# A change to a kernel

A Trainium2 kernel in Tile. Each change is traced through the code before it is run; then its result is given, and at the end why.

## The inputs

The reference program's inputs, by name, type and shape:

~~~text
x: float32 [64, 128, 256]
ctx_1024: float32 [64, 128, 256]
mask_BxSxS2_ik1: int32 [64, 128, 128]
L0_attn_W_attn: float32 [256, 768]
L0_attn_b_attn: float32 [768]
L0_attn_W_proj: float32 [256, 256]
L0_attn_b_proj: float32 [256]
L0_attn_bias_table: float32 [32, 16]
L0_xattn_Wq: float32 [256, 256]
L0_xattn_Wk: float32 [256, 256]
L0_xattn_Wv: float32 [256, 256]
L0_xattn_Wo: float32 [256, 256]
L0_ffn_w_gate: float32 [704, 256]
L0_ffn_w_up: float32 [704, 256]
L0_ffn_w_down: float32 [256, 704]
~~~

## The kernel

This version passes the check below.

~~~python
import math
from contextlib import ExitStack
import concourse.bass as bass
import concourse.tile as tile
from concourse import mybir
from concourse.masks import make_identity
from concourse._compat import with_exitstack
F32 = mybir.dt.float32
BF16 = mybir.dt.bfloat16
I32 = mybir.dt.int32
AF = mybir.ActivationFunctionType
ALU = mybir.AluOpType
AX = mybir.AxisListType
P = 128
NB, T, C = 64, 128, 256
H, DK = 16, 16
NHG, NHR = 4, 4
NBUCKET = 32
FF = 704
QB = 16
GB = 4
GT = GB * T
NEG = -(2.0**100)
EPS = 1e-5
BELOW_ONE = 1.0 - 2.0**-24
ROUND_C = 1.5 * 2.0**22
EXP_BITS = 0x7F800000
WB = 88
NKD = 6
@with_exitstack
def kernel_body(
    ctx: ExitStack,
    tc: tile.TileContext,
    x, cx, mask, wq1, wk1, wv1, bq1, bk1, bv1, wp1, bp1, table, onehot, flip,
    wq2, wk2, kone, wv2, wo2, w_gate, w_up, w_down, out,
):
    nc = tc.nc
    PSUM = bass.MemoryType.PSUM
    const = ctx.enter_context(tc.tile_pool(name="const", bufs=1))
    ps_mm = ctx.enter_context(tc.tile_pool(name="ps_mm", bufs=4, space=PSUM))
    ps_sc = ctx.enter_context(tc.tile_pool(name="ps_sc", bufs=4, space=PSUM))
    def mm_tile(name):
        return ps_mm.tile([P, 512], F32, tag="mm", name=name)
    ident = const.tile([P, P], F32, name="ident")
    make_identity(nc, ident)
    ident_b = const.tile([P, P], BF16, name="ident_b")
    nc.vector.tensor_copy(ident_b, ident)
    eps_t = const.tile([P, 1], F32, name="eps_t")
    nc.vector.memset(eps_t, EPS)
    def load_w(src, name):
        t = const.tile([P, src.shape[0] // P, src.shape[1]], F32, name=name)
        nc.sync.dma_start(t, src.rearrange("(c p) n -> p c n", p=P))
        return t
    def load_rows(src, name):
        t = const.tile([P, src.shape[1]], F32, name=name)
        nc.sync.dma_start(t, src.to_broadcast([P, src.shape[1]]))
        return t
    def load_flat(src, name):
        t = const.tile(list(src.shape), F32, name=name)
        nc.sync.dma_start(t, src)
        return t
    wk2_sb, wv2_sb = load_w(wk2, "wk2_sb"), load_w(wv2, "wv2_sb")
    wq1_sb, wk1_sb, wv1_sb = load_w(wq1, "wq1_sb"), load_w(wk1, "wk1_sb"), load_w(wv1, "wv1_sb")
    wp1_sb = load_w(wp1, "wp1_sb")
    wq2_sb, wo2_sb = load_w(wq2, "wq2_sb"), load_w(wo2, "wo2_sb")
    bq1_sb, bk1_sb, kone_sb = load_flat(bq1, "bq1_sb"), load_flat(bk1, "bk1_sb"), load_flat(kone, "kone_sb")
    bv1_sb, bp1_sb = load_rows(bv1, "bv1_sb"), load_rows(bp1, "bp1_sb")
    NPAD = 3
    pads = []
    for i in range(NPAD):
        t = const.tile([P, NHG, P], F32, name=f"pad{i}")
        nc.gpsimd.memset(t, 0.0)
        pads.append(t)
    def fp4(pool, dst, src, rows, n, tag, nm):
        nb = n // QB
        amax = pool.tile([P, nb], F32, tag=f"{tag}_amax", name=f"amax_{nm}")[:rows]
        rec = pool.tile([P, nb], F32, tag=f"{tag}_rec", name=f"rec_{nm}")[:rows]
        xn = pool.tile([P, n], F32, tag=f"{tag}_xn", name=f"xn_{nm}")[:rows]
        st = pool.tile([P, n], F32, tag=f"{tag}_st", name=f"st_{nm}")[:rows]
        def blk(ap):
            return ap.rearrange("p (b k) -> p b k", k=QB)
        def bcast(ap):
            return ap.unsqueeze(2).to_broadcast([rows, nb, QB])
        nc.vector.tensor_reduce(amax, blk(src), AX.X, ALU.max, apply_absolute_value=True)
        nc.vector.tensor_scalar(amax, amax, 1.0 / 6.0, 1e-12, ALU.mult, ALU.max)
        nc.vector.reciprocal(rec, amax)
        nc.vector.tensor_tensor(blk(xn), blk(src), bcast(rec), ALU.mult)
        nc.vector.tensor_scalar(xn, xn, BELOW_ONE, None, ALU.mult)
        nc.vector.tensor_scalar(xn.bitcast(I32), xn.bitcast(I32), 1, None, ALU.bitwise_or)
        nc.vector.tensor_scalar(st.bitcast(I32), xn.bitcast(I32), EXP_BITS, None, ALU.bitwise_and)
        nc.vector.tensor_scalar(st, st, 1.0, ROUND_C, ALU.max, ALU.mult)
        nc.vector.tensor_tensor(xn, xn, st, ALU.add)
        nc.gpsimd.tensor_tensor(xn, xn, st, ALU.subtract)
        nc.gpsimd.tensor_tensor(blk(dst), blk(xn), bcast(amax), ALU.mult)
    wgu = const.tile([P, 2, 2, FF], F32, name="wgu")
    wd = const.tile([P, NKD, C], F32, name="wd")
    bias_q = const.tile([P, NHR, NHG, T], F32, name="bias_q")
    bias_k = const.tile([P, NHR, NHG, T], F32, name="bias_k")
    with tc.tile_pool(name="bprep", bufs=1) as bp, tc.tile_pool(
        name="bdram", bufs=1, space=bass.MemoryType.DRAM
    ) as bd:
        tab_sb = bp.tile([NBUCKET + 1, H], F32, name="tab_sb")
        nc.scalar.dma_start(tab_sb, table)
        oh_sb = bp.tile([NBUCKET + 1, 2, 256], F32, name="oh_sb")
        nc.scalar.dma_start(oh_sb, onehot)
        flip_sb = bp.tile([P, P], F32, name="flip_sb")
        nc.scalar.dma_start(flip_sb, flip)
        line = mm_tile("line")
        nc.tensor.matmul(line[:H, :], tab_sb, oh_sb.rearrange("b o j -> b (o j)"), start=True, stop=True)
        line_sb = bp.tile([H, 2, 256], F32, name="line_sb")
        nc.vector.tensor_copy(line_sb.rearrange("h o j -> h (o j)"), line[:H, :])
        line_d = bd.tile([H, 2, 256], F32, name="line_d")
        nc.sync.dma_start(line_d, line_sb)
        for o, dst in ((0, bias_q), (1, bias_k)):
            rev = bp.tile([P, NHR, NHG, T], F32, name=f"rev{o}")
            for r in range(NHR):
                src = bass.AP(
                    tensor=line_d.tensor,
                    offset=line_d.offset + r * 512 + o * 256,
                    ap=[[1, P], [NHR * 512, NHG], [1, T]],
                )
                nc.sync.dma_start(rev[:, r], src)
            for r in range(NHR):
                fp = mm_tile(f"fl{o}{r}")
                nc.tensor.matmul(fp, flip_sb, rev[:, r].rearrange("p g t -> p (g t)"), start=True, stop=True)
                nc.scalar.copy(dst[:, r].rearrange("p g t -> p (g t)"), fp)
    with tc.tile_pool(name="wprep", bufs=1) as wpool:
        for m, src in ((0, w_gate), (1, w_up)):
            wn = wpool.tile([P, 8, C], F32, tag="wn", name=f"wn{m}")
            wf = wn.rearrange("p a k -> p (a k)")
            nc.scalar.dma_start(wn[:WB], src.rearrange("(a p) k -> p a k", p=WB))
            fp4(wpool, wf[:WB], wf[:WB], WB, 8 * C, "w", f"w{m}")
            for a in range(8):
                tp = mm_tile(f"wt{m}{a}")
                for k in range(2):
                    nc.tensor.transpose(tp[:, k * P : k * P + WB], wn[:WB, a, k * P : (k + 1) * P], ident[:WB, :WB])
                nc.scalar.copy(
                    wgu[:, :, m, a * WB : (a + 1) * WB],
                    tp[:, : 2 * P].rearrange("p (k n) -> p k n", k=2)[:, :, :WB],
                )
        wn = wpool.tile([P, 2, FF], F32, tag="wn", name="wnd")
        wf = wn.rearrange("p a k -> p (a k)")
        nc.scalar.dma_start(wn, w_down.rearrange("(a p) k -> p a k", p=P))
        fp4(wpool, wf, wf, P, 2 * FF, "w", "wd")
        for kt in range(NKD):
            kn = min(P, FF - kt * P)
            tp = mm_tile(f"wdt{kt}")
            for a in range(2):
                nc.tensor.transpose(tp[:kn, a * P : (a + 1) * P], wn[:, a, kt * P : kt * P + kn], ident)
            nc.scalar.copy(wd[:kn, kt, :], tp[:kn, :C])
    io = ctx.enter_context(tc.tile_pool(name="io", bufs=2))
    act = ctx.enter_context(tc.tile_pool(name="act", bufs=1))
    qk = ctx.enter_context(tc.tile_pool(name="qk", bufs=2))
    att = ctx.enter_context(tc.tile_pool(name="att", bufs=2))
    ff = ctx.enter_context(tc.tile_pool(name="ff", bufs=1))
    small = ctx.enter_context(tc.tile_pool(name="small", bufs=4))
    n_pad = [0]
    def layernorm(src, nm):
        st = small.tile([P, GB, 6], F32, tag="bn", name=f"bn_{nm}")
        mv = small.tile([P, GB, 2], F32, tag="mv", name=f"mv_{nm}")
        for b in range(GB):
            nc.vector.bn_stats(st[:, b], src[:, b])
            nc.vector.bn_aggr(mv[:, b], st[:, b])
        rs = small.tile([P, GB], F32, tag="rs", name=f"rs_{nm}")
        nc.scalar.activation(rs, mv[:, :, 1], AF.Sqrt, bias=eps_t)
        nc.vector.reciprocal(rs, rs)
        xn = act.tile([P, GB, C], F32, tag="xn", name=f"ln_{nm}")
        for b in range(GB):
            nc.vector.tensor_scalar(
                xn[:, b], src[:, b], mv[:, b, 0:1], rs[:, b : b + 1], ALU.subtract, ALU.mult
            )
        return xn
    def transposed(src, tag, nm):
        dst = act.tile([P, 2, GT], F32, tag=tag, name=f"tr_{nm}")
        for c in range(2):
            tp = mm_tile(f"tp_{nm}_{c}")
            for b in range(GB):
                nc.tensor.transpose(tp[:, b * T : (b + 1) * T], src[:, b, c * P : (c + 1) * P], ident)
            nc.scalar.copy(dst[:, c], tp)
        return dst
    def heads_t(srcT, w, tag, nm, bias=None, scale=None):
        dst = qk.tile([P, NHG, GT], F32, tag=tag, name=f"{tag}_{nm}")
        for g in range(NHG):
            pp = mm_tile(f"pp_{tag}_{nm}_{g}")
            for c in range(2):
                nc.tensor.matmul(pp, w[:, c, g * P : (g + 1) * P], srcT[:, c], start=(c == 0), stop=(c == 1))
            if bias is None:
                nc.scalar.mul(dst[:, g], pp, scale)
            elif scale is None:
                nc.scalar.activation(dst[:, g], pp, AF.Identity, bias=bias[:, g : g + 1])
            else:
                nc.vector.tensor_scalar(dst[:, g], pp, bias[:, g : g + 1], scale, ALU.add, ALU.mult)
        return dst
    def values(srcT, w, nm, bias=None):
        dst = qk.tile([P, GB, H, DK + 1], F32, tag="v", name=f"v_{nm}")
        nc.gpsimd.memset(dst[:, :, :, DK : DK + 1], 1.0)
        for b in range(GB):
            vp = mm_tile(f"vp_{nm}_{b}")
            for c in range(2):
                nc.tensor.matmul(vp[:, :C], srcT[:, c, b * T : (b + 1) * T], w[:, c], start=(c == 0), stop=(c == 1))
            v3 = vp[:, :C].rearrange("p (h d) -> p h d", d=DK)
            if bias is None:
                nc.scalar.copy(dst[:, b, :, :DK], v3)
            else:
                nc.vector.tensor_tensor(
                    dst[:, b, :, :DK], v3, bias.rearrange("p (h d) -> p h d", d=DK), ALU.add
                )
        return dst
    def scores(lhs, rhs, b, nm, nmask=None, transposed_out=False, rhs_local=False):
        cols = slice(b * T, (b + 1) * T)
        banks = [ps_sc.tile([P, NHG, T], F32, tag="sc", name=f"sc_{nm}_{r}") for r in range(NHR)]
        for g in range(NHG):
            for r in range(NHR):
                rows = slice(32 * r, 32 * r + 32)
                nc.tensor.matmul(
                    banks[r][:, g],
                    lhs[rows, g, cols],
                    rhs[rows, g, :] if rhs_local else rhs[rows, g, cols],
                    start=(nmask is None or g == 0),
                    stop=(nmask is None),
                    skip_group_check=nmask is not None,
                )
        if nmask is not None:
            for r in range(NHR):
                m, i4 = nmask[:, b], ident_b
                l, rr = (m, i4) if transposed_out else (i4, m)
                nc.tensor.matmul(
                    banks[r],
                    l,
                    rr.unsqueeze(1).to_broadcast([P, NHG, T]),
                    start=False,
                    stop=True,
                    skip_group_check=True,
                )
        return banks
    def attention(b, qT, kT, v, nm, nmask=None):
        pad = pads[n_pad[0] % NPAD]
        n_pad[0] += 1
        banks = scores(qT, kT, b, f"{nm}a", nmask)
        for r in range(NHR):
            src = banks[r]
            if nmask is None:
                src = att.tile([P, NHG, T], F32, tag="sb", name=f"sb_{nm}_{r}")
                nc.vector.tensor_tensor(src, banks[r], bias_q[:, r], ALU.add)
            nc.vector.tensor_reduce(pad[:, :, 32 * r : 32 * r + 1], src, AX.X, ALU.max, negate=True)
        pt = mm_tile(f"pt_{nm}")
        for g in range(NHG):
            nc.tensor.transpose(pt[:, g * T : (g + 1) * T], pad[:, g], ident)
        qa = att.tile([P, NHG, T], F32, tag="qa", name=f"qa_{nm}")
        nc.vector.tensor_tensor(
            qa, pt.rearrange("p (g t) -> p g t", g=NHG), qT[:, :, b * T : (b + 1) * T], ALU.add
        )
        banks = scores(kT, qa, b, f"{nm}b", nmask, transposed_out=True, rhs_local=True)
        pr = att.tile([P, NHR, NHG, T], F32, tag="pr", name=f"pr_{nm}")
        for r in range(NHR):
            src = banks[r]
            if nmask is None:
                src = pr[:, r]
                nc.vector.tensor_tensor(src, banks[r], bias_k[:, r], ALU.add)
            nc.scalar.activation(pr[:, r], src, AF.Exp)
        yp = mm_tile(f"yp_{nm}")
        y3 = yp[:, : H * (DK + 1)].rearrange("p (h d) -> p h d", d=DK + 1)
        for g in range(NHG):
            for r in range(NHR):
                h = 4 * g + r
                nc.tensor.matmul(y3[:, h], pr[:, r, g], v[:, b, h], start=True, stop=True)
        rden = small.tile([P, H], F32, tag="rden", name=f"rden_{nm}")
        nc.vector.reciprocal(rden, y3[:, :, DK])
        y = att.tile([P, C], F32, tag="y", name=f"y_{nm}")
        nc.vector.tensor_tensor(
            y.rearrange("p (h d) -> p h d", d=DK),
            y3[:, :, :DK],
            rden.unsqueeze(2).to_broadcast([P, H, DK]),
            ALU.mult,
        )
        return y
    def project(y, w, resid, dst, nm):
        tp = mm_tile(f"yt_{nm}")
        for c in range(2):
            nc.tensor.transpose(tp[:, c * P : (c + 1) * P], y[:, c * P : (c + 1) * P], ident)
        yT = att.tile([P, 2, T], F32, tag="yT", name=f"yT_{nm}")
        nc.scalar.copy(yT.rearrange("p c t -> p (c t)"), tp[:, :C])
        po = mm_tile(f"po_{nm}")
        for c in range(2):
            nc.tensor.matmul(po[:, :C], yT[:, c], w[:, c], start=(c == 0), stop=(c == 1))
        nc.vector.tensor_tensor(dst, po[:, :C], resid, ALU.add)
    for gi in range(NB // GB):
        bs = slice(gi * GB, (gi + 1) * GB)
        xg = io.tile([P, GB, C], F32, tag="xg", name=f"xg{gi}")
        nc.sync.dma_start(xg, x[bs].rearrange("b t d -> t b d"))
        cg = io.tile([P, GB, C], F32, tag="cg", name=f"cg{gi}")
        nc.sync.dma_start(cg, cx[bs].rearrange("b t d -> t b d"))
        mg = io.tile([P, GB, T], I32, tag="mg", name=f"mg{gi}")
        nc.sync.dma_start(mg, mask[bs].rearrange("b t s -> t b s"))
        lnT = transposed(layernorm(xg, f"a{gi}"), "lnT", f"a{gi}")
        qT = heads_t(lnT, wq1_sb, "qT", f"a{gi}", bq1_sb, 1.0 / math.sqrt(DK))
        kT = heads_t(lnT, wk1_sb, "kT", f"a{gi}", bk1_sb)
        v = values(lnT, wv1_sb, f"a{gi}", bv1_sb)
        xb = act.tile([P, GB, C], F32, tag="xb", name=f"xb{gi}")
        nc.gpsimd.tensor_tensor(xb, xg, bp1_sb.unsqueeze(1).to_broadcast([P, GB, C]), ALU.add)
        x1 = act.tile([P, GB, C], F32, tag="x1", name=f"x1_{gi}")
        for b in range(GB):
            y = attention(b, qT, kT, v, f"a{gi}_{b}")
            project(y, wp1_sb, xb[:, b], x1[:, b], f"a{gi}_{b}")
        nm = act.tile([P, GB, T], BF16, tag="nm", name=f"nm{gi}")
        nc.vector.tensor_scalar(nm, mg, 0.0, NEG, ALU.is_equal, ALU.mult)
        cT = transposed(cg, "cT", f"c{gi}")
        kT = heads_t(cT, wk2_sb, "kT", f"c{gi}", kone_sb)
        v = values(cT, wv2_sb, f"c{gi}")
        lnT = transposed(layernorm(x1, f"c{gi}"), "lnT", f"d{gi}")
        qT = heads_t(lnT, wq2_sb, "qT", f"c{gi}", scale=1.0 / math.sqrt(DK))
        x2 = act.tile([P, GB, C], F32, tag="x2", name=f"x2_{gi}")
        for b in range(GB):
            y = attention(b, qT, kT, v, f"c{gi}_{b}", nm)
            project(y, wo2_sb, x1[:, b], x2[:, b], f"c{gi}_{b}")
        ln = layernorm(x2, f"f{gi}")
        lnf = ln.rearrange("p b d -> p (b d)")
        fp4(ff, lnf, lnf, P, GB * C, "q", f"x{gi}")
        xT = transposed(ln, "lnT", f"f{gi}")
        og = io.tile([P, GB, C], F32, tag="og", name=f"og{gi}")
        for b in range(GB):
            cols = slice(b * T, (b + 1) * T)
            hf = ff.tile([P, FF], F32, tag="hf", name=f"hf{gi}_{b}", bufs=2)
            for half in range(2):
                nn = slice(half * (FF // 2), (half + 1) * (FF // 2))
                gp = mm_tile(f"gp{gi}_{b}_{half}")
                up = mm_tile(f"up{gi}_{b}_{half}")
                for m, dst in ((0, gp), (1, up)):
                    for c in range(2):
                        nc.tensor.matmul(
                            dst[:, : FF // 2], xT[:, c, cols], wgu[:, c, m, nn], start=(c == 0), stop=(c == 1)
                        )
                nc.scalar.activation(hf[:, nn], gp[:, : FF // 2], AF.Silu)
                nc.vector.tensor_tensor(hf[:, nn], up[:, : FF // 2], hf[:, nn], ALU.mult)
            fp4(ff, hf, hf, P, FF, "q", f"h{gi}_{b}")
            hT = ff.tile([P, NKD, T], F32, tag="hT", name=f"hT{gi}_{b}")
            for k0, k1 in ((0, 4), (4, NKD)):
                tp = mm_tile(f"ht{gi}_{b}_{k0}")
                for kt in range(k0, k1):
                    kn = min(P, FF - kt * P)
                    nc.tensor.transpose(
                        tp[:kn, (kt - k0) * T : (kt - k0 + 1) * T], hf[:, kt * P : kt * P + kn], ident
                    )
                if k0 == 0:
                    nc.scalar.copy(hT[:, 0:4].rearrange("p k t -> p (k t)"), tp)
                else:
                    nc.scalar.copy(hT[:, 4], tp[:, :T])
                    nc.scalar.copy(hT[:64, 5], tp[:64, T : 2 * T])
            po = mm_tile(f"dp{gi}_{b}")
            for kt in range(NKD):
                kn = min(P, FF - kt * P)
                nc.tensor.matmul(po[:, :C], hT[:kn, kt], wd[:kn, kt], start=(kt == 0), stop=(kt == NKD - 1))
            nc.vector.tensor_tensor(og[:, b], po[:, :C], x2[:, b], ALU.add)
        nc.scalar.dma_start(out[bs].rearrange("b t d -> t b d"), og)
def _buckets():
    import numpy as np
    max_exact = NBUCKET // 2
    hot = np.zeros((NBUCKET + 1, 255), np.float32)
    for j in range(255):
        d = j - 127
        if d < 0:
            hot[NBUCKET, j] = 1.0
            continue
        b = d
        if d >= max_exact:
            b = max_exact + int(math.log(d / max_exact) / math.log(128 / max_exact) * (NBUCKET - max_exact))
        hot[min(b, NBUCKET - 1), j] = 1.0
    both = np.zeros((NBUCKET + 1, 2, 256), np.float32)
    both[:, 0, :255] = hot[:, ::-1]
    both[:, 1, :255] = hot
    return both
def _padded_heads(w):
    import numpy as np
    o = np.zeros(w.shape[:-1] + (NHG, NHR, 32), w.dtype)
    o[..., 1 : 1 + DK] = w.reshape(w.shape[:-1] + (NHG, NHR, DK))
    return o
def _layout(i):
    import numpy as np
    wa, ba = i["L0_attn_W_attn"], i["L0_attn_b_attn"]
    def cols(w):
        return _padded_heads(w).reshape(w.shape[0], NHG * P)
    def rows(b, one=False):
        o = _padded_heads(b)
        if one:
            o[..., 0] = 1.0
        return np.ascontiguousarray(o.reshape(NHG, P).T)
    table = np.full((NBUCKET + 1, H), NEG, np.float32)
    table[:NBUCKET] = i["L0_attn_bias_table"]
    zero = np.zeros((C,), np.float32)
    return {
        "x": i["x"],
        "cx": i["ctx_1024"],
        "mask": i["mask_BxSxS2_ik1"],
        "wq1": cols(wa[:, :C]),
        "wk1": cols(wa[:, C : 2 * C]),
        "wv1": wa[:, 2 * C :],
        "bq1": rows(ba[:C]),
        "bk1": rows(ba[C : 2 * C], one=True),
        "bv1": ba[2 * C :].reshape(1, C),
        "wp1": i["L0_attn_W_proj"],
        "bp1": i["L0_attn_b_proj"].reshape(1, C),
        "table": table,
        "onehot": _buckets(),
        "flip": np.eye(P, dtype=np.float32)[::-1],
        "wq2": cols(i["L0_xattn_Wq"].T),
        "wk2": cols(i["L0_xattn_Wk"].T),
        "kone": rows(zero, one=True),
        "wv2": i["L0_xattn_Wv"].T,
        "wo2": i["L0_xattn_Wo"].T,
        "w_gate": i["L0_ffn_w_gate"],
        "w_up": i["L0_ffn_w_up"],
        "w_down": i["L0_ffn_w_down"],
    }
def kernel(**inputs):
    import numpy as _np
    import concourse.bacc as _bacc
    from concourse.bass_utils import run_bass_kernel_spmd as _run
    nc = _bacc.Bacc("TRN2", target_bir_lowering=False, num_devices=1)
    arrays, args = {}, []
    for name, a in _layout({k: _np.asarray(v) for k, v in inputs.items()}).items():
        a = _np.ascontiguousarray(a)
        arrays[f"in_{name}_dram"] = a
        args.append(nc.dram_tensor(f"in_{name}_dram", a.shape, mybir.dt.from_np(a.dtype), kind="ExternalInput").ap())
    args.append(nc.dram_tensor("out_0_dram", (NB, T, C), F32, kind="ExternalOutput").ap())
    with tile.TileContext(nc) as tc:
        kernel_body(tc, *args)
    r = _run(nc, [arrays], core_ids=[0])
    return r.results[0]["out_0_dram"]
~~~

## The check

Each version is built for the chip and then run in the instruction-level simulator with its race detector on. The run must end, and the outputs must be finite and agree with the reference within bounds. A version can fail by a data race, a semaphore race, a deadlock, NaN or inf, wrong values, a read of memory that it has not written, or a refusal by the build. The simulator fills memory that was never written with NaN and refuses most reads of bytes that still belong to an earlier tile. Tile gives a tile its slot at its first write; tiles of one tag take their slots in the order in which the code first writes them, while other ready work may be reordered; a deadlock over slots is found when the kernel is built.

## Change 1, to the kernel above

~~~diff
--- before.py
+++ after.py
@@ -18,7 +18,7 @@
 NBUCKET = 32
 FF = 704
 QB = 16
-GB = 4
+GB = 2
 GT = GB * T
 NEG = -(2.0**100)
 EPS = 1e-5
@@ -149,10 +149,10 @@
                 nc.tensor.transpose(tp[:kn, a * P : (a + 1) * P], wn[:, a, kt * P : kt * P + kn], ident)
             nc.scalar.copy(wd[:kn, kt, :], tp[:kn, :C])
     io = ctx.enter_context(tc.tile_pool(name="io", bufs=2))
-    act = ctx.enter_context(tc.tile_pool(name="act", bufs=1))
-    qk = ctx.enter_context(tc.tile_pool(name="qk", bufs=2))
+    act = ctx.enter_context(tc.tile_pool(name="act", bufs=2))
+    qk = ctx.enter_context(tc.tile_pool(name="qk", bufs=3))
     att = ctx.enter_context(tc.tile_pool(name="att", bufs=2))
-    ff = ctx.enter_context(tc.tile_pool(name="ff", bufs=1))
+    ff = ctx.enter_context(tc.tile_pool(name="ff", bufs=2))
     small = ctx.enter_context(tc.tile_pool(name="small", bufs=4))
     n_pad = [0]
     def layernorm(src, nm):
@@ -176,12 +176,12 @@
             tp = mm_tile(f"tp_{nm}_{c}")
             for b in range(GB):
                 nc.tensor.transpose(tp[:, b * T : (b + 1) * T], src[:, b, c * P : (c + 1) * P], ident)
-            nc.scalar.copy(dst[:, c], tp)
+            nc.scalar.copy(dst[:, c], tp[:, :GT])
         return dst
     def heads_t(srcT, w, tag, nm, bias=None, scale=None):
         dst = qk.tile([P, NHG, GT], F32, tag=tag, name=f"{tag}_{nm}")
         for g in range(NHG):
-            pp = mm_tile(f"pp_{tag}_{nm}_{g}")
+            pp = mm_tile(f"pp_{tag}_{nm}_{g}")[:, :GT]
             for c in range(2):
                 nc.tensor.matmul(pp, w[:, c, g * P : (g + 1) * P], srcT[:, c], start=(c == 0), stop=(c == 1))
             if bias is None:
@@ -233,94 +233,106 @@
                     skip_group_check=True,
                 )
         return banks
-    def attention(b, qT, kT, v, nm, nmask=None):
-        pad = pads[n_pad[0] % NPAD]
-        n_pad[0] += 1
-        banks = scores(qT, kT, b, f"{nm}a", nmask)
-        for r in range(NHR):
-            src = banks[r]
-            if nmask is None:
-                src = att.tile([P, NHG, T], F32, tag="sb", name=f"sb_{nm}_{r}")
-                nc.vector.tensor_tensor(src, banks[r], bias_q[:, r], ALU.add)
-            nc.vector.tensor_reduce(pad[:, :, 32 * r : 32 * r + 1], src, AX.X, ALU.max, negate=True)
-        pt = mm_tile(f"pt_{nm}")
-        for g in range(NHG):
-            nc.tensor.transpose(pt[:, g * T : (g + 1) * T], pad[:, g], ident)
-        qa = att.tile([P, NHG, T], F32, tag="qa", name=f"qa_{nm}")
-        nc.vector.tensor_tensor(
-            qa, pt.rearrange("p (g t) -> p g t", g=NHG), qT[:, :, b * T : (b + 1) * T], ALU.add
-        )
-        banks = scores(kT, qa, b, f"{nm}b", nmask, transposed_out=True, rhs_local=True)
-        pr = att.tile([P, NHR, NHG, T], F32, tag="pr", name=f"pr_{nm}")
-        for r in range(NHR):
-            src = banks[r]
-            if nmask is None:
-                src = pr[:, r]
-                nc.vector.tensor_tensor(src, banks[r], bias_k[:, r], ALU.add)
-            nc.scalar.activation(pr[:, r], src, AF.Exp)
-        yp = mm_tile(f"yp_{nm}")
-        y3 = yp[:, : H * (DK + 1)].rearrange("p (h d) -> p h d", d=DK + 1)
-        for g in range(NHG):
-            for r in range(NHR):
-                h = 4 * g + r
-                nc.tensor.matmul(y3[:, h], pr[:, r, g], v[:, b, h], start=True, stop=True)
-        rden = small.tile([P, H], F32, tag="rden", name=f"rden_{nm}")
-        nc.vector.reciprocal(rden, y3[:, :, DK])
-        y = att.tile([P, C], F32, tag="y", name=f"y_{nm}")
-        nc.vector.tensor_tensor(
-            y.rearrange("p (h d) -> p h d", d=DK),
-            y3[:, :, :DK],
-            rden.unsqueeze(2).to_broadcast([P, H, DK]),
-            ALU.mult,
-        )
-        return y
-    def project(y, w, resid, dst, nm):
-        tp = mm_tile(f"yt_{nm}")
-        for c in range(2):
-            nc.tensor.transpose(tp[:, c * P : (c + 1) * P], y[:, c * P : (c + 1) * P], ident)
-        yT = att.tile([P, 2, T], F32, tag="yT", name=f"yT_{nm}")
-        nc.scalar.copy(yT.rearrange("p c t -> p (c t)"), tp[:, :C])
-        po = mm_tile(f"po_{nm}")
-        for c in range(2):
-            nc.tensor.matmul(po[:, :C], yT[:, c], w[:, c], start=(c == 0), stop=(c == 1))
-        nc.vector.tensor_tensor(dst, po[:, :C], resid, ALU.add)
-    for gi in range(NB // GB):
+    class Attention:
+        def __init__(self, b, qT, kT, v, w, resid, dst, nm, nmask=None):
+            self.b, self.qT, self.kT, self.v, self.nm, self.nmask = b, qT, kT, v, nm, nmask
+            self.w, self.resid, self.dst = w, resid, dst
+        def maxima(self):
+            self.pad = pads[n_pad[0] % NPAD]
+            n_pad[0] += 1
+            banks = scores(self.qT, self.kT, self.b, f"{self.nm}a", self.nmask)
+            for r in range(NHR):
+                src = banks[r]
+                if self.nmask is None:
+                    src = att.tile([P, NHG, T], F32, tag="sb", name=f"sb_{self.nm}_{r}")
+                    nc.vector.tensor_tensor(src, banks[r], bias_q[:, r], ALU.add)
+                nc.vector.tensor_reduce(self.pad[:, :, 32 * r : 32 * r + 1], src, AX.X, ALU.max, negate=True)
+        def exps(self):
+            pt = mm_tile(f"pt_{self.nm}")
+            for g in range(NHG):
+                nc.tensor.transpose(pt[:, g * T : (g + 1) * T], self.pad[:, g], ident)
+            qa = att.tile([P, NHG, T], F32, tag="qa", name=f"qa_{self.nm}")
+            nc.vector.tensor_tensor(
+                qa,
+                pt.rearrange("p (g t) -> p g t", g=NHG),
+                self.qT[:, :, self.b * T : (self.b + 1) * T],
+                ALU.add,
+            )
+            banks = scores(self.kT, qa, self.b, f"{self.nm}b", self.nmask, transposed_out=True, rhs_local=True)
+            self.pr = att.tile([P, NHR, NHG, T], F32, tag="pr", name=f"pr_{self.nm}")
+            for r in range(NHR):
+                src = banks[r]
+                if self.nmask is None:
+                    src = self.pr[:, r]
+                    nc.vector.tensor_tensor(src, banks[r], bias_k[:, r], ALU.add)
+                nc.scalar.activation(self.pr[:, r], src, AF.Exp)
+        def output(self):
+            yp = mm_tile(f"yp_{self.nm}")
+            y3 = yp[:, : H * (DK + 1)].rearrange("p (h d) -> p h d", d=DK + 1)
+            for g in range(NHG):
+                for r in range(NHR):
+                    h = 4 * g + r
+                    nc.tensor.matmul(y3[:, h], self.pr[:, r, g], self.v[:, self.b, h], start=True, stop=True)
+            rden = small.tile([P, H], F32, tag="rden", name=f"rden_{self.nm}")
+            nc.vector.reciprocal(rden, y3[:, :, DK])
+            y = att.tile([P, C], F32, tag="y", name=f"y_{self.nm}")
+            nc.vector.tensor_tensor(
+                y.rearrange("p (h d) -> p h d", d=DK),
+                y3[:, :, :DK],
+                rden.unsqueeze(2).to_broadcast([P, H, DK]),
+                ALU.mult,
+            )
+            tp = mm_tile(f"yt_{self.nm}")
+            for c in range(2):
+                nc.tensor.transpose(tp[:, c * P : (c + 1) * P], y[:, c * P : (c + 1) * P], ident)
+            yT = att.tile([P, 2, T], F32, tag="yT", name=f"yT_{self.nm}")
+            nc.scalar.copy(yT.rearrange("p c t -> p (c t)"), tp[:, :C])
+            po = mm_tile(f"po_{self.nm}")
+            for c in range(2):
+                nc.tensor.matmul(po[:, :C], yT[:, c], self.w[:, c], start=(c == 0), stop=(c == 1))
+            nc.vector.tensor_tensor(self.dst, po[:, :C], self.resid, ALU.add)
+    NG = NB // GB
+    x1s, x2s = {}, {}
+    def self_units(gi):
         bs = slice(gi * GB, (gi + 1) * GB)
         xg = io.tile([P, GB, C], F32, tag="xg", name=f"xg{gi}")
         nc.sync.dma_start(xg, x[bs].rearrange("b t d -> t b d"))
-        cg = io.tile([P, GB, C], F32, tag="cg", name=f"cg{gi}")
-        nc.sync.dma_start(cg, cx[bs].rearrange("b t d -> t b d"))
-        mg = io.tile([P, GB, T], I32, tag="mg", name=f"mg{gi}")
-        nc.sync.dma_start(mg, mask[bs].rearrange("b t s -> t b s"))
         lnT = transposed(layernorm(xg, f"a{gi}"), "lnT", f"a{gi}")
         qT = heads_t(lnT, wq1_sb, "qT", f"a{gi}", bq1_sb, 1.0 / math.sqrt(DK))
         kT = heads_t(lnT, wk1_sb, "kT", f"a{gi}", bk1_sb)
         v = values(lnT, wv1_sb, f"a{gi}", bv1_sb)
         xb = act.tile([P, GB, C], F32, tag="xb", name=f"xb{gi}")
         nc.gpsimd.tensor_tensor(xb, xg, bp1_sb.unsqueeze(1).to_broadcast([P, GB, C]), ALU.add)
-        x1 = act.tile([P, GB, C], F32, tag="x1", name=f"x1_{gi}")
-        for b in range(GB):
-            y = attention(b, qT, kT, v, f"a{gi}_{b}")
-            project(y, wp1_sb, xb[:, b], x1[:, b], f"a{gi}_{b}")
+        x1 = x1s[gi] = act.tile([P, GB, C], F32, tag="x1", name=f"x1_{gi}")
+        return [Attention(b, qT, kT, v, wp1_sb, xb[:, b], x1[:, b], f"a{gi}_{b}") for b in range(GB)]
+    def cross_units(gi):
+        bs = slice(gi * GB, (gi + 1) * GB)
+        cg = io.tile([P, GB, C], F32, tag="cg", name=f"cg{gi}")
+        nc.sync.dma_start(cg, cx[bs].rearrange("b t d -> t b d"))
+        mg = io.tile([P, GB, T], I32, tag="mg", name=f"mg{gi}")
+        nc.sync.dma_start(mg, mask[bs].rearrange("b t s -> t b s"))
         nm = act.tile([P, GB, T], BF16, tag="nm", name=f"nm{gi}")
         nc.vector.tensor_scalar(nm, mg, 0.0, NEG, ALU.is_equal, ALU.mult)
         cT = transposed(cg, "cT", f"c{gi}")
         kT = heads_t(cT, wk2_sb, "kT", f"c{gi}", kone_sb)
         v = values(cT, wv2_sb, f"c{gi}")
+        x1 = x1s.pop(gi)
         lnT = transposed(layernorm(x1, f"c{gi}"), "lnT", f"d{gi}")
         qT = heads_t(lnT, wq2_sb, "qT", f"c{gi}", scale=1.0 / math.sqrt(DK))
-        x2 = act.tile([P, GB, C], F32, tag="x2", name=f"x2_{gi}")
-        for b in range(GB):
-            y = attention(b, qT, kT, v, f"c{gi}_{b}", nm)
-            project(y, wo2_sb, x1[:, b], x2[:, b], f"c{gi}_{b}")
+        x2 = x2s[gi] = act.tile([P, GB, C], F32, tag="x2", name=f"x2_{gi}")
+        return [Attention(b, qT, kT, v, wo2_sb, x1[:, b], x2[:, b], f"c{gi}_{b}", nm) for b in range(GB)]
+    def ffn(gi):
+        bs = slice(gi * GB, (gi + 1) * GB)
+        x2 = x2s.pop(gi)
         ln = layernorm(x2, f"f{gi}")
         lnf = ln.rearrange("p b d -> p (b d)")
         fp4(ff, lnf, lnf, P, GB * C, "q", f"x{gi}")
-        xT = transposed(ln, "lnT", f"f{gi}")
-        og = io.tile([P, GB, C], F32, tag="og", name=f"og{gi}")
+        yield
+        xT = transposed(ln, "fT", f"f{gi}")
+        hfs = []
         for b in range(GB):
             cols = slice(b * T, (b + 1) * T)
-            hf = ff.tile([P, FF], F32, tag="hf", name=f"hf{gi}_{b}", bufs=2)
+            hf = ff.tile([P, FF], F32, tag="hf", name=f"hf{gi}_{b}", bufs=3)
             for half in range(2):
                 nn = slice(half * (FF // 2), (half + 1) * (FF // 2))
                 gp = mm_tile(f"gp{gi}_{b}_{half}")
@@ -332,7 +344,14 @@
                         )
                 nc.scalar.activation(hf[:, nn], gp[:, : FF // 2], AF.Silu)
                 nc.vector.tensor_tensor(hf[:, nn], up[:, : FF // 2], hf[:, nn], ALU.mult)
-            fp4(ff, hf, hf, P, FF, "q", f"h{gi}_{b}")
+            hfs.append(hf)
+        yield
+        for b in range(GB):
+            fp4(ff, hfs[b], hfs[b], P, FF, "q", f"h{gi}_{b}")
+        yield
+        og = io.tile([P, GB, C], F32, tag="og", name=f"og{gi}")
+        for b in range(GB):
+            hf = hfs[b]
             hT = ff.tile([P, NKD, T], F32, tag="hT", name=f"hT{gi}_{b}")
             for k0, k1 in ((0, 4), (4, NKD)):
                 tp = mm_tile(f"ht{gi}_{b}_{k0}")
@@ -352,6 +371,50 @@
                 nc.tensor.matmul(po[:, :C], hT[:kn, kt], wd[:kn, kt], start=(kt == 0), stop=(kt == NKD - 1))
             nc.vector.tensor_tensor(og[:, b], po[:, :C], x2[:, b], ALU.add)
         nc.scalar.dma_start(out[bs].rearrange("b t d -> t b d"), og)
+    def units():
+        for m in range(NG + 1):
+            mine = self_units(m) if m < NG else [None] * GB
+            theirs = None
+            for b in range(GB):
+                if mine[b] is not None:
+                    yield mine[b]
+                if m >= 1:
+                    if theirs is None:
+                        theirs = cross_units(m - 1)
+                    yield theirs[b]
+    AHEAD = 2
+    feed = units()
+    flight = []
+    running = []
+    started = 0
+    n_out = 0
+    done = False
+    while not done or flight or running or started < NG:
+        due = [u for u in flight if u.stage == 2]
+        ready = [u for u in flight if u.stage == 1]
+        if ready and (done or len(ready) >= AHEAD):
+            ready[0].exps()
+            ready[0].stage = 2
+        for u in due:
+            u.output()
+            flight.remove(u)
+            n_out += 1
+        if running:
+            for f in list(running):
+                if next(f, True) is True:
+                    running.remove(f)
+        else:
+            if started < NG and started in x2s and not any(u.dst.name == x2s[started].name for u in flight):
+                running.append(ffn(started))
+                started += 1
+        if not done:
+            u = next(feed, None)
+            if u is None:
+                done = True
+            else:
+                u.maxima()
+                u.stage = 1
+                flight.append(u)
 def _buckets():
     import numpy as np
     max_exact = NBUCKET // 2
~~~

### Trace

1. The diff, hunk by hunk.
- `GB` goes from 4 to 2, so GT = 256 and NB // GB = 32 groups.
- Pools: `act` 1 to 2 bufs, `qk` 2 to 3, `ff` 1 to 2. PSUM is unchanged: tag "mm" has 4 banks, "sc" 4.
- `transposed` and `heads_t` slice the mm tile to `:GT`.
- `attention` and `project` become class `Attention` with `maxima`, `exps`, `output`.
- The group body splits into `self_units`, `cross_units` and generator `ffn` (three yields; new tag "fT"; "hf" with bufs=3).
- `units()` interleaves self and cross units. The driver loop orders stages with `AHEAD = 2`.

2. Shapes. `tp[:, :GT]` is 256 columns and the two transposes fill exactly those. `pp` is [P, 256], and `srcT[:, c]` is 256 wide. `dst` in `values` is [P, 2, 16, 17]. Each matmul output stays within one 2 KiB bank. Operand memories are as before: the Pool instructions read only SBUF.

3. Space, bytes per partition:
- const: weights 24576, rows 2048, pads 6144, wgu 11264, wd 6144, biases 16384, identities 768, small ones; about 67.5 K.
- io 14336; act 14848 x 2 = 29696; qk 10368 x 3 = 31104; att 28672.
- ff 8448 + 6144 + 11968 = 26560; small about 600.
- Sum about 198400, against about 208 KiB. It fits by more than 5 KiB.

4. Driver, first trips. `due` and `ready` are computed at the top, so a unit fed at trip k gets `exps` at k+2 and `output` at k+3.
- Trip 1 feeds s0_0; trip 2 feeds s0_1.
- Trip 3: exps s0_0, feed s1_0.
- Trip 4: exps s0_1, output s0_0, then `next(feed)` calls `cross_units(0)` and feeds c0_0.
- Trip 5: exps s1_0, output s0_1, feed s1_1.
- Trip 6 feeds c0_1; trip 7 feeds s2_0; trip 8 calls `cross_units(1)`.

5. Pads: do three suffice? Pad n%3 is rewritten by unit n+3 at trip n+4 (u_n is fed at trip n+1). Its reader, exps of u_n, is at trip n+3, earlier in the code. The zero columns outside `32 * r` stay untouched. Closed.

6. Does `cross_units` read a complete x1? `layernorm(x1, ...)` reads `src[:, b]` for b = 0 and 1. At trip 4 only `self.dst` of s0_0, that is x1_0[:, 0], has been written. The write of x1_0[:, 1] is s0_1's `output`, at trip 5. The traced `bn_stats` therefore precedes the write in the code and has no producer; Tile would order the later write behind it as a WAR. For group 1, s1_1 is fed at trip 5 and output at trip 8, before that trip's feed. So only group 0 is wrong, but it is wrong on every schedule. This is a fault of the unwritten-read kind, seen in the simulator.

7. Something at build time would come before that, so slots are traced next. qT, kT (3 slots): self_units(2) at trip 7 needs a0's slot, last used at trip 4. cross_units(1) at trip 8 needs a1's, last used by exps at trip 7. v: cross_units(1) needs v_a1, last read by s1_1's output at trip 8, before the feed. x1_2 is first written at trip 10, while x1_0's last reader c0_1 outputs at trip 9. xb and nm close likewise. hf: a generator writes two, and generators do not overlap, so the third slot is spare.

8. x2, two slots, is the tile whose reader is paced differently. `ffn(0)` may start once c0_1 has been output, trip 9. The branch is `if running: ... else: ... running.append(ffn(started))`, so starting costs a trip of its own. The four `next` calls fall on trips 10, 11, 12, 13; the last ends the generator. The next start is trip 14. So ffn(n) starts at 9 + 5n and its last segment is at 13 + 5n. Groups are fed every four trips.

9. The first write of x2_{n+2} is output of its b=0 cross unit, at 15 + 4n. The last reader of x2_n is `nc.vector.tensor_tensor(og[:, b], po[:, :C], x2[:, b], ALU.add)`, at 13 + 5n.
- n = 0: write 15, last read 13. Good.
- n = 2: write 23, last read 23. Outputs run before `running` within a trip, so the write is already ahead in the code.
- n = 3: write 27, last read 28.
- n = 10: write 55, last read 63.
- n = 20: write 95, last read 113.
The lag grows by one trip per group.

10. Is a lag fatal by itself? At n = 3 the blocked write holds one "mm" bank, `po`, because that write is what reads it. Other ready work may be scheduled around it, so ffn(3) could finish in the remaining three banks. A small lag closes through reordering.

11. The larger lag: n = 10. Cross outputs at trips 55, 57, 59 and 61 write x2_12 (both halves) and x2_13 (both halves). x2_12 waits for x2_10's slot; x2_13 comes after it in tag order and needs x2_11's. Each of these outputs has its `po_` tile written by a matmul and held until the blocked add reads it. That is four "mm" tiles, all four banks. ffn(10)'s last segment, trip 63, needs new tiles `ht10_0_0` and `dp10_0` of the same tag, and tiles of one tag are first written in code order, so these cannot pass the four held ones. x2_10 is not released until `dp10` is read. The cycle is: po banks wait for the x2 slot, the x2 slot waits for ffn(10), ffn(10) waits for an mm bank. With 32 groups this is reached, whatever other work is reordered.

12. Is there an escape in the driver? `done` becomes true only after 128 units, about trip 129, long after trip 63. Nothing holds back the feed when ffn lags. The guard with `u.dst.name` only delays ffn further. Whether a sliced view offers `.name` is not shown in the printed lines.

13. Rest: the "fT" tag separates xT from "lnT", and xT is consumed in the next segment. The nmask accumulation group is unchanged: `start` at g == 0 in each bank, and the four row tiles write different banks. og, two slots, is used within one segment.

14. Weighing. Two faults are certain: group 0's layernorm reads x1_0[:, 1] before any write (simulator), and the five-trip ffn against four-trip groups exhausts x2 slots and then mm banks. The slot cycle is found when the kernel is built, before any instruction is simulated, so it is met first. The forecast is a deadlock, with the unwritten read as runner-up.

Verdict before the run: it deadlocks (chance of passing: 3 in 100).

### Result

The version deadlocked.

~~~text
DeadlockException: Deadlock detected!
Tile x2_8_5801 (needed by I-6159, InstTensorTensor from kernel.py::293) is waiting for a slot of tag 'x2' of pool 'act' (bufs=2); all of that tag's slots are held by x2_6_4519, x2_7_5154.
Tile nm11_7686 (needed by I-7687, InstTensorScalarPtr from kernel.py::315) is waiting for a slot of tag 'nm' of pool 'act' (bufs=2); all of that tag's slots are held by nm10_7009, nm9_6359.
Tile mg13_8966 (needed by I-8967, InstDMACopy from kernel.py::313) is waiting for a slot of tag 'mg' of pool 'io' (bufs=2); all of that tag's slots are held by mg11_7684, mg12_8319.
Tile xb12_7539 (needed by I-7540, InstTensorTensor from kernel.py::305) is waiting for a slot of tag 'xb' of pool 'act' (bufs=2); all of that tag's slots are held by xb10_6227, xb11_6904.
Tile cg12_8317 (needed by I-8318, InstDMACopy from kernel.py::311) is waiting for a slot of tag 'cg' of pool 'io' (bufs=2); all of that tag's slots are held by cg10_7005, cg11_7682.
Tile xg14_8753 (needed by I-8754, InstDMACopy from kernel.py::299) is waiting for a slot of tag 'xg' of pool 'io' (bufs=2); all of that tag's slots are held by xg12_7472, xg13_8119.
Tile v_c10_7037 (needed by I-7038, InstMemset from kernel.py::196) is waiting for a slot of tag 'v' of pool 'qk' (bufs=3); all of that tag's slots are held by v_a10_6217, v_a11_6894, v_c9_6387.
Tile x1_10_6229 (needed by I-6670, InstTensorTensor from kernel.py::293) is waiting for a slot of tag 'x1' of pool 'act' (bufs=2); all of that tag's slots are held by x1_8_4945, x1_9_5579.
Tile ht6_0_0_6797 (needed by I-6798, InstMatmult from kernel.py::360) is waiting for a slot of tag 'mm' of pool 'ps_mm' (bufs=4); all of that tag's slots are held by po_a10_0_6667, po_c8_0_6156, po_c8_1_6526, po_c9_0_6791.
If the tiles on a line above must be live at the same time, raise bufs= for their tag or give some of them another tag.
  line 488, in kernel: with tile.TileContext(nc) as tc:
~~~

## Trying a fix

Steps 8 to 11 found the cycle. It closes earlier: x2_8 waits behind x2_6 and x2_7, ht6_0_0 behind po_c8_0, po_c8_1, po_c9_0 and po_a10_0, trip 43. Step 6's early x1 read is separate and recurs at x1_31; ordering both self units first cures both.

~~~diff
--- before.py
+++ after.py
@@ -379,4 +379,5 @@
                 if mine[b] is not None:
                     yield mine[b]
+            for b in range(GB):
                 if m >= 1:
                     if theirs is None:
@@ -404,5 +405,5 @@
                 if next(f, True) is True:
                     running.remove(f)
-        else:
+        if not running:
             if started < NG and started in x2s and not any(u.dst.name == x2s[started].name for u in flight):
                 running.append(ffn(started))
~~~

ffn(n) now starts at 9 + 4n and ends at 13 + 4n; x2_{n+2} is first written at 16 + 4n, but x2_31 at trip 130. Every cross_units call follows its second self output: trip 5 for group 0, trip 127 for group 31. The new order moves the qT, kT, v, nm and xb lifetimes; recounted, each reused slot is free earlier in the code. Pads and space are unchanged. The remaining risk is a fault that simulation alone shows. Chance of passing: 90 in 100.

The patched version passed the check.

The build and the simulation confirm that the schedule closes; the patched version was not run on a chip. By the trips, the patch cures both faults: starting `ffn` in its predecessor's last trip matches the pace, and the new order puts both self outputs before `cross_units`. Neither hunk ran alone. Given up is the alternation of self and cross units inside a group; idle trips before the first and last `cross_units` could keep it.

## Why change 1 failed

The check's text gives the rule: tiles of one tag are first written in code order, so `ht6_0_0` cannot take a bank before the `po_` tiles that the code writes earlier, and those hold all four banks until the blocked adds have read them. Output a10_0 is blocked by a different tag: it needs `x1`, and both `x1` slots are still read by the blocked c8 and c9 adds. The first kernel finished each group's FFN before the next group.

A read needs its writer earlier in the code; there, every `project` preceded `layernorm(x1, ...)`.

On a chip. The build stops while the instructions are being ordered, so no program exists and nothing reaches a chip.

The trace in hindsight. The forecast was right. Steps 8 and 9 decided it: five trips against four.

Step 11 is false in "The larger lag: n = 10" and "ffn(10)'s last segment, trip 63, needs new tiles". The cycle closes four groups sooner, at n = 6. Step 11 did not look for the first such group: the cross outputs alone would fill the four banks at n = 8, by the outputs at trips 47, 49, 51 and 53 against a last segment at 53. It also counted only cross outputs as holders; at n = 6 a self output holds the fourth bank.

Step 6 is false in "So only group 0 is wrong". With no self units left at m = 32, `cross_units(31)` falls on trip 127 and the output of s31_1 on trip 128. The failing version never reached the simulator, so neither early read was seen in a run. In the patched version the outputs of s0_1 (trip 5) and s31_1 (trip 127) share a trip with the `cross_units` call that reads them, output first.

Step 12 left open whether a slice has `.name`; the build got past that guard, so it has.

Step 13 is false in "xT is consumed in the next segment": `xT` is written and read in one segment, between the first and the second `yield`. What crosses a `yield` there is `ln`. This does not change the forecast.

To carry over. When a serial loop becomes staggered stages, count trips per group for producer and consumer, the trip that only starts or ends a generator included. If the consumer takes more, find the first group where blocked writers of every kind, those waiting on other tags too, hold all the slots of a tag that the lagging stage needs, in PSUM or in SBUF. Count the first and last groups on their own, since fewer units stand between producer and reader there.
